# A change to a kernel

A Trainium2 kernel in raw Bass. Each change is traced through the code before it is run; then its result is given, and at the end why.

## The inputs

From the reference program:

~~~python
kernel_name = 'mk_flamingo_gated_d2_seqx_r8_a7bb2d'
~~~

The reference program's inputs, by name, type and shape:

~~~text
x: float32 [64, 64, 256]
ctx_2048: float32 [64, 64, 256]
g_xattn: float32 [2]
g_ffn: float32 [2]
L0_xattn_q_w: float32 [256, 2048]
L0_xattn_q_b: float32 [2048]
L0_xattn_k_w: float32 [256, 2048]
L0_xattn_k_b: float32 [2048]
L0_xattn_v_w: float32 [256, 2048]
L0_xattn_v_b: float32 [2048]
L0_xattn_ki_w: float32 [256, 2048]
L0_xattn_ki_b: float32 [2048]
L0_xattn_vi_w: float32 [256, 2048]
L0_xattn_vi_b: float32 [2048]
L0_xattn_o_w: float32 [2048, 256]
L0_xattn_o_b: float32 [256]
L0_xattn_nq_s: float32 [2048]
L0_xattn_nkt_s: float32 [2048]
L0_xattn_nki_s: float32 [2048]
L0_ffn_W: float32 [256, 256]
L0_ffn_b: float32 [256]
L0_ffn_lora_A: float32 [8, 16, 256]
L0_ffn_lora_B: float32 [8, 256, 16]
L0_ffn_gate_w: float32 [8, 256]
L0_ffn_gate_b: float32 [8]
L1_ffn_A: float32 [8, 64, 256]
L1_ffn_Bw: float32 [8, 256, 64]
L1_ffn_Wg: float32 [8, 256]
~~~

## The kernel

This version passes the check below. Parts that the changes do not touch are left out, as marked.

~~~python
from contextlib import ExitStack
import concourse.bass as bass
from concourse import mybir
F32 = mybir.dt.float32
F32R = mybir.dt.float32r
I32 = mybir.dt.int32
ALU = mybir.AluOpType
ACT = mybir.ActivationFunctionType
AXX = mybir.AxisListType.X
P = 128
BATCH, SEQ, D = 64, 64, 256
H, HD = 16, 128
INNER = H * HD
DC = D // P
NT = 4
GT = NT * P
NG = BATCH * SEQ // GT
# ... lines 18 to 24 left out
class Signal:
    def __init__(self, sem, per):
        self.sem, self.per = sem, per
    def wait(self, eng, g, i):
        value = g * self.per + (i + 1)
        if isinstance(g, int) and value <= 0:
            return
        eng.wait_ge(self.sem, value)
class Chain:
    def __init__(self, eng, sem):
        self.eng, self.sem, self.base, self.n = eng, sem, 0, 0
    def start(self, base):
        self.base, self.n = base, 0
    def mark(self, ins):
        self.n += 1
        ins.then_inc(self.sem, 1)
    def wait(self):
        self.eng.wait_ge(self.sem, self.base + self.n)
    def link(self, ins):
        self.mark(ins)
        self.wait()
# ... lines 46 to 50 left out
        chain.link(dve.scalar_tensor_tensor(out=t, in0=t, scalar=-0.5, in1=v, op0=ALU.mult, op1=ALU.mult))
        chain.link(dve.scalar_tensor_tensor(out=y, in0=t, scalar=1.5, in1=y, op0=ALU.add, op1=ALU.mult))
def moments(dve, chain, mean, var_eps, t, stats):
    chain.mark(dve.tensor_tensor(mean, stats[:, :, 1], stats[:, :, 4], ALU.add))
    chain.mark(dve.tensor_tensor(t, stats[:, :, 1], stats[:, :, 4], ALU.subtract))
    chain.link(dve.tensor_tensor(var_eps, stats[:, :, 2], stats[:, :, 5], ALU.add))
    chain.mark(dve.tensor_scalar(mean, mean, 0.5, None, ALU.mult))
    chain.link(dve.tensor_tensor(t, t, t, ALU.mult))
    chain.link(dve.scalar_tensor_tensor(out=t, in0=t, scalar=0.25 * D, in1=var_eps, op0=ALU.mult, op1=ALU.add))
    chain.link(dve.tensor_scalar(var_eps, t, 1.0 / D, LN_EPS, ALU.mult, ALU.add))
def identity(pool, sem, ident):
    pool.memset(ident, 0.0).then_inc(sem, 1)
    pool.wait_ge(sem, 1)
    pool.affine_select(out=ident, in_=ident, compare_op=ALU.not_equal, fill=1.0, base=0,
# ... lines 65 to 72 stand in the diff
        def sb(name, shape, dt=F32):
            return stack.enter_context(nc.sbuf_tensor(name, shape, dt))
        def sem(name):
            return stack.enter_context(nc.semaphore(name))
        def signal(name, per):
            return Signal(sem(name), per)
        w_hi = {n: sb(f"{n}_hi", [P, DC, INNER], F32R) for n in "qkv"}
# ... lines 80 to 87 stand in the diff
        qscale = sb("qscale", [P, H])
        qbias = sb("qbias", [P, H])
        tg = sb("tg", [P, 2])
        obias = sb("obias", [P, D])
        xin = sb("xin", [P, NT, D])
        cin = sb("cin", [P, NT, D])
# ... lines 94 to 96 left out
        rstd = sb("rstd", [P, NT])
        nt_t = sb("nt_t", [P, NT])
        sums = sb("sums", [P, 2 * NT])
# ... lines 100 to 124 stand in the diff
        prob = sb("prob", [P, NT, SEQ])
        rr = sb("rr", [P, NT, SEQ])
        pt = sb("pt", [P, NT, P])
        ao_hi = sb("ao_hi", [P, GT], F32R)
        ao_lo = sb("ao_lo", [P, GT], F32R)
        diag = sb("diag", [P, NT, P])
        xres = sb("xres", [P, NT, D])
        banks = [stack.enter_context(nc.psum_tensor(f"bank{i}", [P, 512], F32)) for i in range(8)]
        o_ps, pj_ps, at_ps, pv_ps, tr_ps, gr_ps = banks[0:2], banks[2:4], banks[4], banks[5], banks[6], banks[7]
        s_ident = sem("s_ident")
        s_ones = sem("s_ones")
        s_vec = sem("s_vec")
# ... lines 137 to 143 stand in the diff
        s_prepev = sem("s_prepev")
        s_ptzero = sem("s_ptzero")
        s_chain = sem("s_chain")
# ... lines 147 to 153 left out
        tr_read = signal("tr_read", NT)
        gr_full = signal("gr_full", NT)
        gr_read = signal("gr_read", NT)
        diag_ready = signal("diag_ready", 1)
        rk_full = signal("rk_full", 1)
        rr_ready = signal("rr_ready", 1)
        split_hi = signal("split_hi", 2)
        split_lo = signal("split_lo", 2)
        pj_full = signal("pj_full", 3 * H)
        pj_read = signal("pj_read", 3 * H)
        qk_full = signal("qk_full", H)
        l_ready = signal("l_ready", H)
        e_ready = signal("e_ready", H)
        p_ready = signal("p_ready", H)
        pt_full = signal("pt_full", H)
        pt_ready = signal("pt_ready", H)
        pv_full = signal("pv_full", H)
        ao_hi_ready = signal("ao_hi_ready", H)
        ao_ready = signal("ao_ready", H)
# ... lines 173 to 178 stand in the diff
                half = slice(c * H // 2, (c + 1) * H // 2)
# ... lines 180 to 185 stand in the diff
            src = {"q": q_w, "k": ki_w, "v": vi_w}
            def load_inputs(g):
                at = g if isinstance(g, int) else bass.ds(g, 1)
                def view(t):
                    return t[at] if isinstance(g, int) else t[at].rearrange("g p t d -> p (g t) d")
                gr_read.wait(sp, g, -1)
                sp.dma_start(xin[:, :, :], view(x_t)).then_inc(xin_in.sem, 16)
                sp.dma_start(cin[:, :, :], view(c_t)).then_inc(cin_in.sem, 16)
# ... lines 194 to 208 stand in the diff
                at = g if isinstance(g, int) else bass.ds(g, 1)
                def view(t):
                    return t[at] if isinstance(g, int) else t[at].rearrange("g p t d -> p (g t) d")
                if not last:
# ... lines 213 to 219 stand in the diff
                sp.dma_start(view(x1_dram), xres[:, :, :]).then_inc(x1_out.sem, 16)
            group(0, False)
            with sp.Fori(1, NG - 1) as g:
                group(g, False)
            group(NG - 1, True)
            x1_out.wait(sp, NG - 1, 15)
        @block.gpsimd
        def _(pool):
            identity(pool, s_ident, ident[:, :])
# ... lines 229 to 235 stand in the diff
            def group(g):
                xres_in.wait(pool, g, 15)
                pool.tensor_tensor(xres[:, :, :], xres[:, :, :],
                                   obias[:, :].unsqueeze(1).to_broadcast([P, NT, D]),
                                   ALU.add).then_inc(xres_ready.sem, 1)
            group(0)
            with pool.Fori(1, NG) as g:
                group(g)
        @block.scalar
        def _(act):
# ... lines 246 to 253 stand in the diff
                               tr_ps[:, 0:D].rearrange("p (c n) -> p c n", c=DC), ACT.Copy)
                act.activation(cs[:, :, t * P:(t + 1) * P],
                               tr_ps[:, D:2 * D].rearrange("p (c n) -> p c n", c=DC), ACT.Copy).then_inc(tr_read.sem, 1)
            def split(g):
# ... lines 258 to 264 stand in the diff
            def attn_hi(g, h):
                pv_full.wait(act, g, h)
                act.activation(ao_hi[:, :], pv_ps[:, :], ACT.Identity,
                               bias=vecs[:, 4 * H + h % H:4 * H + h % H + 1]).then_inc(ao_hi_ready.sem, 1)
            def exps(g, h):
                l_ready.wait(act, g, h)
                act.activation(expo[:, :, :], logit[:, :, :], ACT.Exp).then_inc(e_ready.sem, 1)
            def project(g, h, j):
# ... lines 273 to 299 stand in the diff
                transposed(0, t)
            for i in range(4, len(NAMES)):
                high_part(i)
            split(0)
            for h in range(H):
                step(0, h, True, False)
            split(1)
            with act.Fori(1, NG - 1) as g:
# ... lines 308 to 314 stand in the diff
            def three(out, lhs, rhs, start, stop, **kw):
                pairs = [(0, 0), (0, 1), (1, 0)]
                for n, (a, b) in enumerate(pairs):
                    last = pe.matmul(out, lhs[a], rhs[b], start=start and n == 0, stop=stop and n == 2, **kw)
# ... lines 319 to 359 stand in the diff
                    rr_ready.wait(pe, g, -1)
                for s, src in enumerate((xin, cin)):
                    for c in range(DC):
# ... lines 363 to 390 stand in the diff
                                     v_sb[:, (h // 2) % 2, t, (h % 2) * HD:(h % 2 + 1) * HD],
                                     pt[:, t, :], start=True, stop=True)
# ... lines 393 to 404 stand in the diff
                if h % H == 0:
                    x1_ready.wait(pe, g + h // H, -1)
                for t in range(NT):
                    s = slice(t * P, (t + 1) * P)
                    last = three(o_ps[t // 2][:, (t % 2) * D:(t % 2 + 1) * D], (ao_hi[:, s], ao_lo[:, s]),
                                 (wo_hi[:, h % H, :], wo_lo[:, h % H, :]),
                                 start=h % H == 0 and t % 2 == 0, stop=h % H == H - 1, skip_group_check=True)
                last.then_inc(o_full.sem, 1)
            def bank_for(g, u):
# ... lines 414 to 422 stand in the diff
                    s = slice(t * P, (t + 1) * P)
                    for c in range(DC):
                        last = three(b[:, i * 2 * HD:(i + 1) * 2 * HD], (ct_hi[:, c, s], ct_lo[:, c, s]),
                                     (w_hi["v"][:, c, pair], w_lo["v"][:, c, pair]), start=c == 0, stop=c == DC - 1)
# ... lines 427 to 476 stand in the diff
            chain = Chain(dve, s_chain)
            use = [0]
# ... lines 479 to 537 stand in the diff
                rsqrt(dve, chain, rqk[:, :], nqk_t[:, :], sums_b[:, :])
                for t in range(NT):
                    last = dve.tensor_scalar(diag[:, t, :], ident[:, :], rqk[:, NT + t:NT + t + 1], None, ALU.mult)
                last.then_inc(diag_ready.sem, 1)
            def score_factors(g):
                rk_full.wait(dve, g, 0)
                for t in range(NT):
                    for b in range(2):
                        rows = slice(b * SEQ, (b + 1) * SEQ)
                        last = dve.tensor_scalar(rr[rows, t, :], tr_ps[rows, t * P + b * SEQ:t * P + (b + 1) * SEQ],
                                                 rqk[rows, t:t + 1], float(HD) ** -0.5, ALU.mult, ALU.mult)
                last.then_inc(rr_ready.sem, 1)
            def split(g):
                for n, (lo, hi, src) in enumerate(((ct_lo, ct_hi, cs), (xt_lo, xt_hi, xs))):
                    split_hi.wait(dve, g, n)
                    dve.tensor_tensor(lo[:, :, :], src[:, :, :], hi[:, :, :].bitcast(F32),
                                      ALU.subtract).then_inc(split_lo.sem, 1)
            def prob_copy(g, h):
                pt_full.wait(dve, g, h)
                for q in range(2):
                    for b in range(2):
                        src = at_ps[q * SEQ:(q + 1) * SEQ, 0:2 * P].rearrange("p (t s) -> p t s", t=2)
                        last = dve.tensor_copy(pt[b * SEQ:(b + 1) * SEQ, q::2, b * SEQ:(b + 1) * SEQ],
                                               src[:, :, b * SEQ:(b + 1) * SEQ])
                last.then_inc(pt_ready.sem, 1)
            def attn_lo(g, h):
                v = 4 * H + h % H
                ao_hi_ready.wait(dve, g, h)
# ... lines 566 to 579 stand in the diff
                dve.tensor_tensor(prob[:, :, :], expo[:, :, :], rinv[:, :].unsqueeze(2).to_broadcast([P, NT, SEQ]),
                                  ALU.mult).then_inc(p_ready.sem, 1)
            def residual(g):
                o_full.wait(dve, g, H - 1)
                xres_ready.wait(dve, g, 0)
                for i in range(2):
                    rows = xres[:, 2 * i:2 * i + 2, :].rearrange("p t d -> p (t d)")
                    last = dve.scalar_tensor_tensor(out=rows, in0=o_ps[i][:, :], scalar=tg[:, 0:1], in1=rows,
# ... lines 588 to 636 stand in the diff
    CHAIN_PER = 97
    c_t = ctx.rearrange("b s d -> (b s) d").rearrange("(g t p) d -> g p t d", g=NG, p=P)
    out_t = out.rearrange("b s d -> (b s) d").rearrange("(g t p) d -> g p t d", g=NG, p=P)
# ... lines 640 to 642 left out
    with ExitStack() as stack:
        def sb(name, shape, dt=F32):
            return stack.enter_context(nc.sbuf_tensor(name, shape, dt))
        def sem(name):
            return stack.enter_context(nc.semaphore(name))
# ... lines 648 to 663 left out
        ident = sb("ident2", [P, P])
        tg = sb("tg2", [P, 4])
# ... lines 666 to 690 left out
        cin = sb("cin2", [P, NT, D])
# ... lines 692 to 702 left out
        banks = [stack.enter_context(nc.psum_tensor(f"ban2k{i}", [P, 512], F32)) for i in range(8)]
        s_ident = sem("s_ident2")
        s_const = sem("s_const")
        s_raw = sem("s_rawin")
        s_gate = sem("s_gate2")
        s_tanh = sem("s_tanh2")
        s_scaled = sem("s_scaled")
        s_prep = sem("s_prep2")
        s_prep_hi = sem("s_prep_hi")
        s_prep_lo = sem("s_prep_lo")
        s_chain = sem("s_chain2")
# ... lines 714 to 755 left out
        def _(sp):
            def at(t, g):
                return t[g] if isinstance(g, int) else t[bass.ds(g, 1)].rearrange("g p t d -> p (g t) d")
            def load_x1(g):
                x2_ready.wait(sp, g - 1, 1)
                sp.dma_start(x1[:, :, :], at(x1_dram, g)).then_inc(x1_in.sem, 16)
            def load_ctx(g):
                x3_ready.wait(sp, g - 1, 1)
                sp.dma_start(cin[:, :, :], at(c_t, g)).then_inc(cin_in.sem, 16)
            def store(g):
                y_ready.wait(sp, g, 1)
                sp.dma_start(at(out_t, g), x3[:, :, :]).then_inc(out_sent.sem, 16)
            load_x1(0)
            sp.dma_start(raw_w0[:, :, :], w0.rearrange("(c p) d -> p c d", p=P)).then_inc(s_raw, 16)
            sp.dma_start(raw_a0[:, :], lora_a.rearrange("e r d -> (e r) d")).then_inc(s_raw, 16)
            sp.dma_start(raw_g[:, 0, :], gate_w).then_inc(s_raw, 16)
            sp.dma_start(raw_g[:, 1, :], wg1).then_inc(s_raw, 16)
# ... lines 773 to 781 left out
            out_sent.wait(sp, NG - 1, 15)
        @block.gpsimd
        def _(pool):
            pool.dma_start(tg[:, 0:2], g_xattn.partition_broadcast(P)).then_inc(s_gate, 16)
            pool.dma_start(tg[:, 2:4], g_ffn.partition_broadcast(P)).then_inc(s_gate, 16)
# ... lines 787 to 792 left out
            def group(g):
                xn1_ready.wait(pool, g, 0)
                pool.tensor_tensor(x1[:, :, :], x1[:, :, :], bias0[:, :].unsqueeze(1).to_broadcast([P, NT, D]),
                                   ALU.add).then_inc(x1b_ready.sem, 1)
# ... lines 797 to 818 left out
        def _(act):
            for o in range(2):
                act.dma_start(raw_b0[:, o, :, :], lora_b[:, o * P:(o + 1) * P, :].rearrange("e p r -> p e r")).then_inc(s_raw, 16)
                act.dma_start(raw_b1[:, o, :, :], b1[:, o * P:(o + 1) * P, :].rearrange("e p r -> p e r")).then_inc(s_raw, 16)
            act.dma_start(raw_a1[:, :, :], a1.rearrange("e r d -> (e r) d").rearrange("(c p) d -> p c d", p=P)).then_inc(s_raw, 16)
            act.wait_ge(s_gate, 64)
            act.activation(tg[:, :], tg[:, :], ACT.Tanh).then_inc(s_tanh, 1)
            for u, (_, parts) in enumerate(prep_uses()):
                act.wait_ge(s_prep, u + 1)
# ... lines 828 to 830 left out
            def copies(g, name, dst, ready):
                for i in range(2):
                    full[name].wait(act, g, i)
                    act.activation(dst[:, :, 2 * i * P:2 * (i + 1) * P].rearrange("p c (t n) -> p t c n", t=2),
                                   bank_of(name, i)[:, :].rearrange("p (t c n) -> p t c n", t=2, c=DC),
                                   ACT.Copy).then_inc(ready.sem, 1)
            def stage(name, g):
# ... lines 838 to 846 left out
                elif name == "xa":
                    for i in range(2):
                        full[name].wait(act, g, i)
                        act.activation(xa[:, 2 * i:2 * i + 2, :],
                                       bank_of(name, i)[:, 0:2 * (C0 + E0)].rearrange("p (t n) -> p t n", t=2)[:, :, 0:C0],
                                       ACT.Copy).then_inc(xa_ready.sem, 1)
                    gap_ready.wait(act, g, 0)
                    act.activation(gexp[:, :], best[:, :], ACT.Exp).then_inc(gexp_ready.sem, 1)
                elif name == "xg":
                    full[name].wait(act, g, 0)
                    act.activation(xgt[0][:, :], bank_of(name, 0)[:, :], ACT.Copy).then_inc(xgt_hi_ready.sem, 1)
# ... lines 858 to 862 left out
                elif name == "hm":
                    for t in range(NT):
                        full[name].wait(act, g, t)
                        act.activation(hmt[0][:, t, :, :].rearrange("p k n -> p (k n)"), bank_of(name, t)[:, :],
                                       ACT.Copy).then_inc(hmt_hi_ready.sem, 1)
# ... lines 868 to 877 left out
        def _(pe):
# ... lines 879 to 883 left out
            pe.wait_ge(s_ident, IDENT_READY)
            pe.wait_ge(s_raw, 9 * 16)
            for u, (blocks, _) in enumerate(prep_uses()):
                for src, rows, at in blocks:
                    last = pe.transpose(banks[u][:, at:at + rows], src, ident[0:rows, 0:rows])
                last.then_inc(s_prep, 1)
# ... lines 890 to 899 left out
            def stage(name, g, i, parts, before):
                def bank(j):
                    return take(i, parts, before, name, j)
# ... lines 903 to 1014 left out
        def _(dve):
            chain = Chain(dve, s_chain)
            dve.wait_ge(s_tanh, 1)
            dve.tensor_scalar(bias0[:, :], bias0[:, :], tg[:, 2:3], None, ALU.mult).then_inc(s_scaled, 1)
# ... lines 1019 to 1028 left out
            def layernorm(src, dst, ready):
                for t in range(NT):
                    chain.mark(dve.bn_stats(stats[:, t, :], src[:, t, :]))
                chain.wait()
                moments(dve, chain, mean[:, :], var_eps[:, :], ntmp[:, :], stats)
                rsqrt(dve, chain, rstd[:, :], ntmp[:, :], var_eps[:, :])
                for t in range(NT):
                    last = dve.tensor_scalar(dst[:, t, :], src[:, t, :], mean[:, t:t + 1], rstd[:, t:t + 1],
                                             ALU.subtract, ALU.mult)
                last.then_inc(ready.sem, 1)
            def low_parts(g, name, parts, hi_ready, ready):
                for j in range(2):
                    hi_ready.wait(dve, g, j)
                    hi, lo = [h[:, :, 2 * j * P:2 * (j + 1) * P].rearrange("p c (t n) -> p t c n", t=2) for h in parts]
                    dve.tensor_tensor(lo, bank_of(name, j)[:, :].rearrange("p (t c n) -> p t c n", t=2, c=DC),
                                      hi.bitcast(F32), ALU.subtract).then_inc(ready.sem, 1)
# ... lines 1045 to 1050 left out
            def stage(name, g):
# ... lines 1052 to 1059 left out
                elif name == "xa":
                    for j in range(2):
                        xa_ready.wait(dve, g, j)
                        src = bank_of(name, j)[:, 0:2 * (C0 + E0)].rearrange("p (t n) -> p t n", t=2)[:, :, C0:C0 + E0]
# ... lines 1064 to 1130 left out
                elif name == "hm":
                    for t in range(NT):
                        hmt_hi_ready.wait(dve, g, t)
                        hi, lo = [h[:, t, :, :].rearrange("p k n -> p (k n)") for h in hmt]
# ... lines 1135 to 1187 left out
~~~

## The check

Each version is built for the chip and then run in the instruction-level simulator with its race detector on. The run must end, and the outputs must be finite and agree with the reference within bounds. A version can fail by a data race, a semaphore race, a deadlock, NaN or inf, wrong values, a read of memory that it has not written, or a refusal by the build. The simulator fills memory that was never written with NaN and refuses most reads of bytes that still belong to an earlier tile. The race detector takes semaphore waits and drains, with what follows from them, as order. Queue order serves between TensorE's matmuls and transposes, except in the row-tile case below; on another engine it does not order a compute instruction's write after an earlier compute instruction's read, whatever the distance. It also counts as data races, when nothing orders them, two engines on one PSUM bank and 32-partition quadrant, reads included; two matmuls from different row tiles of one tiling mode into one bank and quadrant; and two Pool instructions in which different Q7 cores both read or both write the same 16 partitions, the cores being counted from each operand's start partition. A wait on an engine's compute instruction covers its earlier compute instructions. Most reads of SBUF or PSUM bytes last written under another tensor's name are refused, padding included.

## Change 1, to the kernel above

~~~diff
--- before.py
+++ after.py
@@ -65,8 +65,13 @@
                        pattern=[[-1, P]], channel_multiplier=1).then_inc(sem, 1)
 IDENT_READY = 2
 def first_attention(nc, x, ctx, g_xattn, q_w, q_b, ki_w, ki_b, vi_w, vi_b, o_w, o_b, nq_s, nki_s, x1_dram):
-    CHAIN_PER = 112
-    EARLY_PER = 12
+    CHAIN_PER = 100
+    PREP_USES = 2 + 2 * 10
+    PREP_BANKS = 6
+    RAW_SLOTS = 3
+    BSQ_READY = 2
+    ATT_LAG, OUT_LAG = 3, 4
+    LN_STEP, TR_STEP, GRAM_STEP = 7, 9, 10
     x_t = x.rearrange("b s d -> (b s) d").rearrange("(g t p) d -> g p t d", g=NG, p=P)
     c_t = ctx.rearrange("b s d -> (b s) d").rearrange("(g t p) d -> g p t d", g=NG, p=P)
     with ExitStack() as stack:
@@ -80,8 +85,9 @@
         w_lo = {n: sb(f"{n}_lo", [P, DC, INNER], F32R) for n in "qkv"}
         wo_hi = sb("wo_hi", [P, H, D], F32R)
         wo_lo = sb("wo_lo", [P, H, D], F32R)
-        gram = sb("gram", [P, 2, DC, D])
-        gram_row = sb("gram_row", [P, 2, D + 2])
+        gram = sb("gram", [P, 2, DC, D + 1])
+        bsq = sb("bsq", [P, 2, H])
+        beta = sb("beta", [P, 2])
         ident = sb("ident", [P, P])
         ones = sb("ones", [P, P])
         vecs = sb("vecs", [P, 5 * H])
@@ -100,25 +106,23 @@
         sums_b = sb("sums_b", [P, 2 * NT])
         rqk = sb("rqk", [P, 2 * NT])
         nqk_t = sb("nqk_t", [P, 2 * NT])
-        gram_t = sb("gram_t", [P, D])
-        gram_j = sb("gram_j", [P, D])
+        gram_j = sb("gram_j", [P, 2, D])
         xs = sb("xs", [P, DC, GT])
         cs = sb("cs", [P, DC, GT])
         rmax = sb("rmax", [P, NT])
         rsum = sb("rsum", [P, NT])
         rinv = sb("rinv", [P, NT])
         prep = ExitStack()
-        raw = [prep.enter_context(nc.sbuf_tensor(f"raw{i}", [P, INNER], F32)) for i in range(2)]
+        raw = [prep.enter_context(nc.sbuf_tensor(f"raw{i}", [P, INNER], F32)) for i in range(RAW_SLOTS)]
         wt = prep.enter_context(nc.sbuf_tensor("wt", [P, H, D + 1], F32))
         vrow = prep.enter_context(nc.sbuf_tensor("vrow", [5 * H, HD], F32))
-        urow = prep.enter_context(nc.sbuf_tensor("urow", [1, D + 1], F32))
         prep.close()
         xt_hi = sb("xt_hi", [P, DC, GT], F32R)
         xt_lo = sb("xt_lo", [P, DC, GT], F32R)
         ct_hi = sb("ct_hi", [P, DC, GT], F32R)
         ct_lo = sb("ct_lo", [P, DC, GT], F32R)
         q_sb = sb("q_sb", [P, GT])
-        k_sb = sb("k_sb", [P, GT])
+        k_sb = sb("k_sb", [P, 2, GT])
         v_sb = sb("v_sb", [P, 2, NT, 2 * HD])
         logit = sb("logit", [P, NT, SEQ])
         expo = sb("expo", [P, NT, SEQ])
@@ -137,7 +141,7 @@
         s_gate = sem("s_gate")
         s_obias = sem("s_obias")
         s_tanh = sem("s_tanh")
-        s_raw = [sem("s_raw0"), sem("s_raw1")]
+        s_raw = [sem(f"s_raw{i}") for i in range(RAW_SLOTS)]
         s_whi = sem("s_whi")
         s_wlo = sem("s_wlo")
         s_prep = sem("s_prep")
@@ -173,6 +177,10 @@
         o_full = signal("o_full", H)
         x1_ready = signal("x1_ready", 1)
         NAMES = [("q", 0), ("q", 1), ("k", 0), ("k", 1), ("v", 0), ("v", 1), ("o", 0), ("o", 1)]
+        def tr_use(n, c, f):
+            return 2 + 10 * n + 4 * c + f
+        def raw_in(eng, i):
+            eng.wait_ge(s_raw[i % RAW_SLOTS], 16 * (i // RAW_SLOTS + 1))
         def weight_parts(i):
             n, c = NAMES[i]
             if n == "o":
@@ -180,6 +188,8 @@
                 return (wo_hi[:, half, :].rearrange("p h d -> p (h d)"),
                         wo_lo[:, half, :].rearrange("p h d -> p (h d)"))
             return w_hi[n][:, c, :], w_lo[n][:, c, :]
+        def live(h, first):
+            return h < H and (h >= 0 or not first)
         block = stack.enter_context(nc.Block())
         @block.sync
         def _(sp):
@@ -194,15 +204,17 @@
             for j, v in enumerate((q_b, nq_s, nki_s, ki_b, vi_b)):
                 sp.dma_start(vrow[j * H:(j + 1) * H, :], v.rearrange("(h d) -> h d", h=H)).then_inc(s_vec, 16)
             for i, (n, c) in enumerate(NAMES):
-                if i >= 2:
-                    sp.wait_ge(s_wlo, i - 1)
-                    if i - 2 < 4:
-                        sp.wait_ge(s_prep, 1 + EARLY_PER * ((i - 2) // 2) + 4 * ((i - 2) % 2) + 4)
+                slot = i % RAW_SLOTS
+                if i >= RAW_SLOTS:
+                    before = i - RAW_SLOTS
+                    sp.wait_ge(s_wlo, before + 1)
+                    if before < 4:
+                        sp.wait_ge(s_prep, 1 + tr_use(before // 2, before % 2, 3))
                 if n == "o":
                     half = o_w.rearrange("(h p) d -> p h d", h=H)[:, c * H // 2:(c + 1) * H // 2, :]
-                    sp.dma_start(raw[i % 2][:, :].rearrange("p (h d) -> p h d", d=D), half).then_inc(s_raw[i % 2], 16)
+                    sp.dma_start(raw[slot][:, :].rearrange("p (h d) -> p h d", d=D), half).then_inc(s_raw[slot], 16)
                 else:
-                    sp.dma_start(raw[i % 2][:, :], src[n][c * P:(c + 1) * P, :]).then_inc(s_raw[i % 2], 16)
+                    sp.dma_start(raw[slot][:, :], src[n][c * P:(c + 1) * P, :]).then_inc(s_raw[slot], 16)
                 if i == 1:
                     load_inputs(0)
             def group(g, last):
@@ -213,7 +225,7 @@
                     load_inputs(g + 1)
                 x1_out.wait(sp, g - 1, 15)
                 if isinstance(g, int) and g == 0:
-                    sp.wait_ge(s_prepev, 1 + 2 * EARLY_PER)
+                    sp.wait_ge(s_prepev, PREP_USES)
                     sp.wait_ge(s_wlo, 8)
                 sp.dma_start(xres[:, :, :], view(x_t)).then_inc(xres_in.sem, 16)
                 x1_ready.wait(sp, g, 0)
@@ -229,7 +241,7 @@
             pool.memset(ones[:, :], 1.0).then_inc(s_ones, 1)
             pool.dma_start(tg[:, :], g_xattn.partition_broadcast(P)).then_inc(s_gate, 16)
             pool.dma_start(obias[:, :], o_b.partition_broadcast(P)).then_inc(s_gate, 16)
-            pool.wait_ge(s_prepev, 1 + 2 * EARLY_PER)
+            pool.wait_ge(s_prepev, PREP_USES)
             pool.wait_ge(s_wlo, 8)
             pool.memset(pt[:, :, :], 0.0).then_inc(s_ptzero, 1)
             pool.wait_ge(s_obias, 1)
@@ -246,8 +258,8 @@
             act.wait_ge(s_gate, 32)
             act.activation(tg[:, :], tg[:, :], ACT.Tanh).then_inc(s_tanh, 1)
             def high_part(i):
-                act.wait_ge(s_raw[i % 2], 16 * (i // 2 + 1))
-                act.activation(weight_parts(i)[0], raw[i % 2][:, :], ACT.Copy).then_inc(s_whi, 1)
+                raw_in(act, i)
+                act.activation(weight_parts(i)[0], raw[i % RAW_SLOTS][:, :], ACT.Copy).then_inc(s_whi, 1)
             def transposed(g, t):
                 tr_full.wait(act, g, t)
                 act.activation(xs[:, :, t * P:(t + 1) * P],
@@ -258,7 +270,7 @@
                 tr_read.wait(act, g, NT - 1)
                 if isinstance(g, int) and g == 0:
                     act.wait_ge(s_wlo, 8)
-                    act.wait_ge(s_prepev, 1 + 2 * EARLY_PER)
+                    act.wait_ge(s_prepev, PREP_USES)
                 pj_full.wait(act, g, -1)
                 act.activation(ct_hi[:, :, :], cs[:, :, :], ACT.Copy).then_inc(split_hi.sem, 1)
                 act.activation(xt_hi[:, :, :], xs[:, :, :], ACT.Copy).then_inc(split_hi.sem, 1)
@@ -273,27 +285,30 @@
                 pj_full.wait(act, g, 3 * h + j)
                 bank = pj_ps[(3 * h + j) % 2]
                 if j == 0:
+                    act.activation(k_sb[:, h % 2, :], bank[:, :], ACT.Identity,
+                                   bias=vecs[:, 3 * H + h:3 * H + h + 1]).then_inc(pj_read.sem, 1)
+                elif j == 1:
                     t = 2 * (h % 2)
                     act.activation(v_sb[:, (h // 2) % 2, t:t + 2, :],
                                    bank[:, :].rearrange("p (t n) -> p t n", t=2), ACT.Copy).then_inc(pj_read.sem, 1)
-                elif j == 1:
-                    act.activation(k_sb[:, :], bank[:, :], ACT.Identity,
-                                   bias=vecs[:, 3 * H + h:3 * H + h + 1]).then_inc(pj_read.sem, 1)
                 else:
                     act.activation(q_sb[:, :], bank[:, :], ACT.Identity, scale=qscale[:, h:h + 1],
                                    bias=qbias[:, h:h + 1]).then_inc(pj_read.sem, 1)
             def step(g, h, first, last):
-                if h >= 2 or not first:
-                    attn_hi(g, h - 2)
+                if 0 < h < H:
+                    project(g, h, 0)
+                if live(h - ATT_LAG, first):
+                    attn_hi(g, h - ATT_LAG)
+                if h == 0:
+                    project(g, h, 0)
                 if h < H:
-                    project(g, h, 0)
-                if (h >= 1 or not first) and h - 1 < H:
+                    project(g, h, 1)
+                if live(h - 1, first):
                     exps(g, h - 1)
                 if h < H:
-                    project(g, h, 1)
                     project(g, h, 2)
-                if not last and 8 <= h < 8 + NT:
-                    transposed(g + 1, h - 8)
+                if not last and TR_STEP <= h < TR_STEP + NT:
+                    transposed(g + 1, h - TR_STEP)
             for i in range(4):
                 high_part(i)
             for t in range(NT):
@@ -308,7 +323,7 @@
                 for h in range(H):
                     step(g, h, False, False)
                 split(g + 1)
-            for h in range(H + 2):
+            for h in range(H + ATT_LAG):
                 step(NG - 1, h, False, True)
         @block.tensor
         def _(pe):
@@ -319,41 +334,36 @@
                 return last
             use = [0]
             def bank():
-                if use[0] >= 8:
-                    pe.wait_ge(s_prepev, use[0] - 7)
+                if use[0] >= PREP_BANKS:
+                    pe.wait_ge(s_prepev, use[0] - PREP_BANKS + 1)
                 use[0] += 1
-                return banks[(use[0] - 1) % 8]
-            pe.wait_ge(s_ident, IDENT_READY)
-            pe.wait_ge(s_vec, 80)
-            pe.transpose(bank()[:, 0:5 * H], vrow[:, :], ident[0:5 * H, 0:5 * H]).then_inc(s_prep, 1)
-            for n in range(2):
+                return banks[(use[0] - 1) % PREP_BANKS]
+            def turn_weight(n):
                 for c in range(DC):
                     i = 2 * n + c
-                    pe.wait_ge(s_raw[i % 2], 16 * (i // 2 + 1))
+                    raw_in(pe, i)
                     for f in range(4):
+                        assert use[0] == tr_use(n, c, f)
                         b = bank()
                         for j in range(4):
                             h = 4 * f + j
-                            last = pe.transpose(b[:, j * P:(j + 1) * P], raw[i % 2][:, h * P:(h + 1) * P], ident[:, :])
+                            last = pe.transpose(b[:, j * P:(j + 1) * P], raw[i % RAW_SLOTS][:, h * P:(h + 1) * P],
+                                                ident[:, :])
                         last.then_inc(s_prep, 1)
-                pe.wait_ge(s_prepev, 1 + EARLY_PER * n + 8)
+            def gram_matrix(n):
+                pe.wait_ge(s_prepev, tr_use(n, DC - 1, 3) + 1)
                 for c in range(DC):
                     b = bank()
                     for h in range(H):
-                        last = pe.matmul(b[:, 0:D], wt[:, h, c * P:(c + 1) * P], wt[:, h, 0:D],
+                        last = pe.matmul(b[:, c * P:D + 1], wt[:, h, c * P:(c + 1) * P], wt[:, h, c * P:D + 1],
                                          start=h == 0, stop=h == H - 1)
                     last.then_inc(s_prep, 1)
-                b = bank()
-                for h in range(H):
-                    v = (0, 3)[n] * H + h
-                    last = pe.matmul(b[0:1, 0:D + 1], vecs[:, v:v + 1], wt[:, h, :], start=h == 0, stop=h == H - 1)
-                last.then_inc(s_prep, 1)
-                b = bank()
-                pe.wait_ge(s_prepev, 1 + EARLY_PER * n + 11)
-                pe.wait_ge(s_ones, 1)
-                pe.matmul(b[:, 0:D + 1], ones[0:1, :], urow[:, :], start=True, stop=True).then_inc(s_prep, 1)
             def transposes(g, t):
                 tr_read.wait(pe, g, t - 1)
+                if isinstance(g, int) and g == 0:
+                    pass
+                elif t > 0:
+                    gr_read.wait(pe, g, t - 1)
                 if t == 0:
                     xn_ready.wait(pe, g, 0)
                     cin_in.wait(pe, g, 15)
@@ -363,28 +373,28 @@
                         last = pe.transpose(tr_ps[:, (2 * s + c) * P:(2 * s + c + 1) * P],
                                             src[:, t, c * P:(c + 1) * P], ident[:, :])
                 last.then_inc(tr_full.sem, 1)
-            def gram_products(g, t):
-                tr_read.wait(pe, g, t)
+            def gram_products(g, t, transposed):
+                tr_read.wait(pe, g, transposed)
                 gr_read.wait(pe, g, t - 1)
-                for n, src in enumerate((xs, cs)):
+                for n, (b, src) in enumerate(((gr_ps, xs), (tr_ps, cs))):
                     for c in range(DC):
-                        last = pe.matmul(gr_ps[:, n * D:(n + 1) * D], src[:, c, t * P:(t + 1) * P],
-                                         gram[:, n, c, :], start=c == 0, stop=c == DC - 1)
+                        last = pe.matmul(b[:, c * P:D + 1], src[:, c, t * P:(t + 1) * P],
+                                         gram[:, n, c, c * P:D + 1], start=c == 0, stop=c == DC - 1)
                 last.then_inc(gr_full.sem, 1)
             def norms(g):
-                tr_read.wait(pe, g, NT - 1)
                 diag_ready.wait(pe, g, 0)
                 pe.matmul(tr_ps[:, :], ones[:, :], diag[:, :, :].rearrange("p t n -> p (t n)"),
                           start=True, stop=True).then_inc(rk_full.sem, 1)
             def prob_transpose(g, h):
                 p_ready.wait(pe, g, h)
+                l_ready.wait(pe, g, min(h + 1, H - 1))
                 for q in range(2):
                     last = pe.transpose(at_ps[:, q * P:(q + 1) * P],
                                         prob[:, 2 * q:2 * q + 2, :].rearrange("p t l -> p (t l)"), ident[:, :])
                 last.then_inc(pt_full.sem, 1)
             def attend(g, h):
                 pt_ready.wait(pe, g, h)
-                pj_read.wait(pe, g, 3 * (h + 1 - h % 2))
+                pj_read.wait(pe, g, 3 * (h + 1 - h % 2) + 1)
                 ao_ready.wait(pe, g, h - 1)
                 for t in range(NT):
                     last = pe.matmul(pv_ps[:, t * P:(t + 1) * P],
@@ -393,12 +403,12 @@
                 last.then_inc(pv_full.sem, 1)
             def scores(g, h):
                 pj_read.wait(pe, g, 3 * h + 2)
-                pt_ready.wait(pe, g, h - 1)
+                pt_ready.wait(pe, g, h + 1 - ATT_LAG)
                 for t in range(NT):
                     for b in range(2):
                         s = slice(t * P + b * SEQ, t * P + (b + 1) * SEQ)
                         last = pe.matmul(at_ps[b * SEQ:(b + 1) * SEQ, t * SEQ:(t + 1) * SEQ],
-                                         q_sb[:, s], k_sb[:, s], start=True, stop=True)
+                                         q_sb[:, s], k_sb[:, h % 2, s], start=True, stop=True)
                 last.then_inc(qk_full.sem, 1)
             def output(g, h):
                 ao_ready.wait(pe, g, h)
@@ -414,9 +424,7 @@
                 pj_read.wait(pe, g, u - 2)
                 return pj_ps[u % 2]
             def values(g, h):
-                b = bank_for(g, 3 * h)
-                if h == 0:
-                    split_lo.wait(pe, g, 0)
+                b = bank_for(g, 3 * h + 1)
                 pair = slice((h - h % 2) * HD, (h - h % 2 + 2) * HD)
                 for i in range(2):
                     t = 2 * (h % 2) + i
@@ -427,50 +435,64 @@
                 last.then_inc(pj_full.sem, 1)
             def project(g, h, j):
                 b = bank_for(g, 3 * h + j)
-                n, hi, lo = (("k", ct_hi, ct_lo), ("q", xt_hi, xt_lo))[j - 1]
+                n, hi, lo = ("k", ct_hi, ct_lo) if j == 0 else ("q", xt_hi, xt_lo)
                 if h == 0:
-                    split_lo.wait(pe, g, j - 1)
+                    split_lo.wait(pe, g, j // 2)
                 cols = slice(h * HD, (h + 1) * HD)
                 for c in range(DC):
                     last = three(b[:, :], (w_hi[n][:, c, cols], w_lo[n][:, c, cols]), (hi[:, c, :], lo[:, c, :]),
                                  start=c == 0, stop=c == DC - 1)
                 last.then_inc(pj_full.sem, 1)
             def step(g, h, first, last):
-                if h >= 2 or not first:
-                    if h - 2 < H:
-                        prob_transpose(g, h - 2)
-                if h >= 3 or not first:
-                    output(g, h - 3)
-                if h >= 2 or not first:
-                    if h - 2 < H:
-                        attend(g, h - 2)
-                if (h >= 1 or not first) and h - 1 < H:
+                if live(h - ATT_LAG, first):
+                    prob_transpose(g, h - ATT_LAG)
+                if live(h - OUT_LAG, first):
+                    output(g, h - OUT_LAG)
+                if 0 < h < H:
+                    project(g, h, 0)
+                if live(h - ATT_LAG, first):
+                    attend(g, h - ATT_LAG)
+                if live(h - 1, first):
                     scores(g, h - 1)
+                if h == 0:
+                    project(g, h, 0)
+                if not last and GRAM_STEP <= h < GRAM_STEP + NT:
+                    gram_products(g + 1, h - GRAM_STEP, h - GRAM_STEP)
                 if h < H:
                     values(g, h)
-                    project(g, h, 1)
                     project(g, h, 2)
                 if not last:
-                    if 8 <= h < 8 + NT:
-                        transposes(g + 1, h - 8)
-                    if 9 <= h < 9 + NT:
-                        gram_products(g + 1, h - 9)
+                    if TR_STEP <= h < TR_STEP + NT:
+                        transposes(g + 1, h - TR_STEP)
                     if h == H - 1:
                         norms(g + 1)
-            pe.wait_ge(s_prepev, 1 + 2 * EARLY_PER)
+            pe.wait_ge(s_ident, IDENT_READY)
+            pe.wait_ge(s_vec, 80)
+            pe.transpose(bank()[:, 0:5 * H], vrow[:, :], ident[0:5 * H, 0:5 * H]).then_inc(s_prep, 1)
+            pe.wait_ge(s_ones, 1)
+            pe.wait_ge(s_chain, BSQ_READY)
+            pe.matmul(bank()[:, 0:2 * H], ones[:, :], bsq[:, :, :].rearrange("p n h -> p (n h)"),
+                      start=True, stop=True).then_inc(s_prep, 1)
+            turn_weight(0)
+            gram_matrix(0)
+            turn_weight(1)
             for t in range(NT):
                 transposes(0, t)
-                gram_products(0, t)
-            norms(0)
+            gram_matrix(1)
+            pe.wait_ge(s_prepev, PREP_USES)
+            for t in range(NT):
+                gram_products(0, t, NT - 1)
             pe.wait_ge(s_wlo, len(NAMES))
             for h in range(H):
-                if h == 2:
+                if h == ATT_LAG:
                     pe.wait_ge(s_ptzero, 1)
                 step(0, h, True, False)
+                if h == 0:
+                    norms(0)
             with pe.Fori(1, NG - 1) as g:
                 for h in range(H):
                     step(g, h, False, False)
-            for h in range(H + 3):
+            for h in range(H + OUT_LAG):
                 step(NG - 1, h, False, True)
         @block.vector
         def _(dve):
@@ -479,59 +501,49 @@
             def prepared():
                 use[0] += 1
                 dve.wait_ge(s_prep, use[0])
-                return banks[(use[0] - 1) % 8]
+                return banks[(use[0] - 1) % PREP_BANKS]
             def low_part(i):
                 hi, lo = weight_parts(i)
                 dve.wait_ge(s_whi, i + 1)
-                dve.tensor_tensor(lo, raw[i % 2][:, :], hi.bitcast(F32), ALU.subtract).then_inc(s_wlo, 1)
-            dve.tensor_copy(vecs[:, :], prepared()[:, 0:5 * H]).then_inc(s_prepev, 1)
-            dve.wait_ge(s_prepev, 1)
-            chain.link(dve.tensor_tensor(qscale[:, :], vecs[:, H:2 * H], vecs[:, 2 * H:3 * H], ALU.mult))
-            chain.mark(dve.tensor_tensor(qbias[:, :], vecs[:, 0:H], qscale[:, :], ALU.mult))
-            dve.wait_ge(s_tanh, 1)
-            dve.tensor_scalar(obias[:, :], obias[:, :], tg[:, 0:1], None, ALU.mult).then_inc(s_obias, 1)
-            for n in range(2):
+                dve.tensor_tensor(lo, raw[i % RAW_SLOTS][:, :], hi.bitcast(F32), ALU.subtract).then_inc(s_wlo, 1)
+            def weight_copies(n):
                 v = (0, 3)[n] * H
-                chain.link(dve.tensor_copy(wt[:, :, D:D + 1], vecs[:, v:v + H].unsqueeze(2)))
+                dve.tensor_copy(wt[:, :, D:D + 1], vecs[:, v:v + H].unsqueeze(2))
                 for c in range(DC):
-                    low_part(2 * n + c)
                     for f in range(4):
                         dve.tensor_copy(wt[:, 4 * f:4 * f + 4, c * P:(c + 1) * P],
                                         prepared()[:, :].rearrange("p (h n) -> p h n", h=4)).then_inc(s_prepev, 1)
-                for c in range(DC):
-                    dve.tensor_copy(gram[:, n, c, :], prepared()[:, 0:D]).then_inc(s_prepev, 1)
-                dve.tensor_copy(urow[:, :], prepared()[0:1, 0:D + 1]).then_inc(s_prepev, 1)
+            def gram_copies(n):
                 b = prepared()
-                dve.tensor_scalar(gram_row[:, n, 0:D], b[:, 0:D], 2.0, None, ALU.mult)
-                dve.tensor_copy(gram_row[:, n, D:D + 1], b[:, D:D + 1]).then_inc(s_prepev, 1)
-            dve.wait_ge(s_prepev, 1 + 2 * EARLY_PER)
+                dve.tensor_copy(gram[:, n, 0, 0:P], b[:, 0:P])
+                dve.tensor_scalar(gram[:, n, 0, P:D + 1], b[:, P:D + 1], 2.0, None, ALU.mult).then_inc(s_prepev, 1)
+                b = prepared()
+                dve.tensor_copy(gram[:, n, 1, P:D], b[:, P:D])
+                dve.tensor_scalar(gram[:, n, 1, D:D + 1], b[:, D:D + 1], 2.0, None, ALU.mult).then_inc(s_prepev, 1)
             def tile_stats(g, t):
                 if t == 0:
                     xin_in.wait(dve, g, 15)
                 chain.mark(dve.bn_stats(stats[:, t, :], xin[:, t, :]))
-            def layernorm(g):
+            def tile_scales(g):
                 chain.wait()
                 moments(dve, chain, mean[:, :], var_eps[:, :], nt_t[:, :], stats)
                 rsqrt(dve, chain, rstd[:, :], nt_t[:, :], var_eps[:, :])
+            def normalise(g):
                 for t in range(NT):
                     last = dve.tensor_scalar(xin[:, t, :], xin[:, t, :], mean[:, t:t + 1], rstd[:, t:t + 1],
                                              ALU.subtract, ALU.mult)
                 last.then_inc(xn_ready.sem, 1)
             def gram_sums(g, t):
                 gr_full.wait(dve, g, t)
-                for n, src in enumerate((xin, cin)):
-                    chain.link(dve.tensor_tensor(gram_t[:, :], gr_ps[:, n * D:(n + 1) * D],
-                                                 gram_row[:, n, 0:D], ALU.add))
-                    last = dve.tensor_tensor_reduce(gram_j[:, :], gram_t[:, :], src[:, t, :], 1.0, 0.0, ALU.mult,
+                for n, (b, src) in enumerate(((gr_ps, xin), (tr_ps, cin))):
+                    last = dve.tensor_tensor_reduce(gram_j[:, n, :], b[:, 0:D], src[:, t, :], 1.0, b[:, D:D + 1], ALU.mult,
                                                     ALU.add, sums[:, n * NT + t:n * NT + t + 1])
-                    if n == 0:
-                        chain.link(last)
                 last.then_inc(gr_read.sem, 1)
             def norm_factors(g):
                 gr_read.wait(dve, g, NT - 1)
                 for n in range(2):
                     half = slice(n * NT, (n + 1) * NT)
-                    chain.mark(dve.tensor_scalar(sums_b[:, half], sums[:, half], gram_row[:, n, D:D + 1],
+                    chain.mark(dve.tensor_scalar(sums_b[:, half], sums[:, half], beta[:, n:n + 1],
                                                  1.0 / INNER, ALU.add, ALU.mult))
                 chain.wait()
                 chain.link(dve.tensor_scalar(sums_b[:, :], sums_b[:, :], RMS_EPS, None, ALU.add))
@@ -566,14 +578,17 @@
                 dve.scalar_tensor_tensor(out=ao_lo[:, :], in0=pv_ps[:, :], scalar=vecs[:, v:v + 1],
                                          in1=ao_hi[:, :].bitcast(F32), op0=ALU.add,
                                          op1=ALU.subtract).then_inc(ao_ready.sem, 1)
-            def softmax(g, h):
+            def logits(g, h):
                 qk_full.wait(dve, g, h)
+                if h == 0:
+                    rr_ready.wait(dve, g, 0)
                 chain.link(dve.tensor_tensor(logit[:, :, :], at_ps[:, 0:NT * SEQ].rearrange("p (t l) -> p t l", t=NT),
                                              rr[:, :, :], ALU.mult))
                 chain.link(dve.tensor_reduce(rmax[:, :], logit[:, :, :], AXX, ALU.max))
                 dve.tensor_tensor(logit[:, :, :], logit[:, :, :],
                                   rmax[:, :].unsqueeze(2).to_broadcast([P, NT, SEQ]),
                                   ALU.subtract).then_inc(l_ready.sem, 1)
+            def probabilities(g, h):
                 e_ready.wait(dve, g, h)
                 chain.link(dve.tensor_reduce(rsum[:, :], expo[:, :, :], AXX, ALU.add))
                 chain.link(dve.reciprocal(rinv[:, :], rsum[:, :]))
@@ -588,49 +603,73 @@
                                                     op0=ALU.mult, op1=ALU.add)
                 last.then_inc(x1_ready.sem, 1)
             def step(g, h, first, last):
-                if h >= 2 or not first:
-                    if h - 2 < H:
-                        prob_copy(g, h - 2)
-                        attn_lo(g, h - 2)
-                if (h >= 1 or not first) and h - 1 < H:
-                    softmax(g, h - 1)
+                if live(h - ATT_LAG, first):
+                    prob_copy(g, h - ATT_LAG)
                 if h == 0 and not first:
+                    split(g)
+                if live(h - 2, first):
+                    probabilities(g, h - 2)
+                if live(h - ATT_LAG, first):
+                    attn_lo(g, h - ATT_LAG)
+                if live(h - 1, first):
+                    logits(g, h - 1)
+                if h == 0:
                     score_factors(g)
-                if h == 2 and not first:
+                if h == OUT_LAG - 1 and not first:
                     residual(g - 1)
                 if not last:
-                    if 3 <= h < 3 + NT:
-                        tile_stats(g + 1, h - 3)
-                    if h == 7:
-                        layernorm(g + 1)
-                    if 9 <= h < 9 + NT:
-                        gram_sums(g + 1, h - 9)
-                    if h == 13:
+                    if LN_STEP - NT <= h < LN_STEP:
+                        tile_stats(g + 1, h - LN_STEP + NT)
+                    if h == LN_STEP:
+                        tile_scales(g + 1)
+                    if h == LN_STEP + 1:
+                        normalise(g + 1)
+                    if GRAM_STEP <= h < GRAM_STEP + NT:
+                        gram_sums(g + 1, h - GRAM_STEP)
+                    if h == GRAM_STEP + NT:
                         norm_factors(g + 1)
+            dve.tensor_copy(vecs[:, :], prepared()[:, 0:5 * H]).then_inc(s_prepev, 1)
+            dve.wait_ge(s_prepev, 1)
+            chain.mark(dve.tensor_tensor(bsq[:, 0, :], vecs[:, 0:H], vecs[:, 0:H], ALU.mult))
+            chain.mark(dve.tensor_tensor(bsq[:, 1, :], vecs[:, 3 * H:4 * H], vecs[:, 3 * H:4 * H], ALU.mult))
+            assert chain.n == BSQ_READY
+            chain.link(dve.tensor_tensor(qscale[:, :], vecs[:, H:2 * H], vecs[:, 2 * H:3 * H], ALU.mult))
+            chain.mark(dve.tensor_tensor(qbias[:, :], vecs[:, 0:H], qscale[:, :], ALU.mult))
+            dve.tensor_reduce(beta[:, :], prepared()[:, 0:2 * H].rearrange("p (n h) -> p n h", n=2), AXX,
+                              ALU.add).then_inc(s_prepev, 1)
+            weight_copies(0)
+            low_part(0)
+            low_part(1)
             for t in range(NT):
                 tile_stats(0, t)
-            layernorm(0)
+            tile_scales(0)
+            normalise(0)
+            gram_copies(0)
+            weight_copies(1)
+            for i in range(2, 6):
+                low_part(i)
+            gram_copies(1)
+            dve.wait_ge(s_prepev, PREP_USES)
+            dve.wait_ge(s_tanh, 1)
+            dve.tensor_scalar(obias[:, :], obias[:, :], tg[:, 0:1], None, ALU.mult).then_inc(s_obias, 1)
+            low_part(6)
             for t in range(NT):
                 gram_sums(0, t)
             norm_factors(0)
-            score_factors(0)
-            for i in range(4, len(NAMES)):
-                low_part(i)
+            low_part(7)
             split(0)
             for h in range(H):
-                if h == 2:
+                if h == ATT_LAG:
                     dve.wait_ge(s_ptzero, 1)
                 step(0, h, True, False)
             done = chain.n
             with dve.Fori(1, NG - 1) as g:
                 chain.start(done + (g - 1) * CHAIN_PER)
-                split(g)
                 for h in range(H):
                     step(g, h, False, False)
                 assert chain.n == CHAIN_PER, chain.n
             chain.start(done + (NG - 2) * CHAIN_PER)
-            split(NG - 1)
-            for h in range(H + 2):
+            for h in range(H + ATT_LAG):
                 step(NG - 1, h, False, True)
             residual(NG - 1)
 def remaining_layers(nc, x1_dram, ctx, g_xattn, g_ffn, w0, b0, lora_a, lora_b, gate_w, gate_b, a1, b1, wg1, out):
~~~

### Trace

1. Hunks, in order.
- Constants: CHAIN_PER 100, PREP_USES 22, six prep banks, three raw slots, lags 3 and 4, steps 7, 9 and 10.
- SBUF: gram gets 257 columns; bsq and beta are new; gram_row, gram_t and urow go; gram_j and k_sb double; raw has three slots.
- s_raw becomes three semaphores; helpers tr_use, raw_in and live appear.
- SP: reload waits, and PREP_USES waits on SP, Pool and ACT.
- ACT: k is projected as j=0, v as j=1; attn_hi has lag 3.
- PE: bank ring of six, triangular gram, the c half of gram_products in tr_ps, new at_ps waits, new step order and preamble.
- DVE: gram_copies, a PSUM initial value in tensor_tensor_reduce, softmax cut into logits and probabilities, new preamble.

2. Does CHAIN_PER agree? The old 112 is 4 stats + 7 moments + 12 gram + 3 norm + 64 softmax + 2R, so the unseen rsqrt has R=11. The new total is 4+7+3+64+22=100. `assert chain.n == CHAIN_PER` holds.

3. Prep numbering. Use 0 is vrow and use 1 is bsq. tr_use(0,0,0)=2 through tr_use(0,1,3)=9, gram 10 and 11, then 12..19, gram 20 and 21. DVE evicts 1, 1, 8, 2, 8, 2 = 22. `bank()` at use 6 waits for prepev 1, the eviction of use 0; at use 21 it waits for 16, use 15 in the same bank 3. gram_matrix waits for 10 and 20, all copies into wt. weight_copies(1) overwrites wt only after gram_copies(0) has waited s_prep 12, so the gram matmuls have read it.

4. `pe.wait_ge(s_chain, BSQ_READY)`: only DVE increments s_chain, and the first two marks are the two bsq writes. The matmul of ones and bsq puts per-head sums on all partitions; the reduce over h gives beta [P,2]. norm_factors reads beta after DVE's own wait for prepev 22.

5. Raw ring. Load 3 (slot 0) waits wlo 1 and prep 6, which is uses 0..5. Load 5 waits wlo 3 and prep 16; load 6 waits wlo 4 and prep 20; load 7 waits wlo 5. wlo implies the ACT read through `s_whi`. Can it lock? low_part(0) follows weight_copies(0), which needs raw 0 and 1 only. PE's turn_weight(1) needs load 3, hence low_part(0), already issued. low_part(4) needs high_part(4), after transposed(0,3), after PE's transposes, after turn_weight(1), whose evictions come before low_part(2). gram_copies(1) then meets gram_matrix(1). No cycle.

6. Overlay. raw occupies 0..24576, wt to 41024, vrow to 41536. New names: xt/ct parts to 16384, q_sb to 18432, k_sb to 22528, v_sb to 30720, logit, expo, prob and rr to 34816, pt to 36864, ao to 40960, diag to 43008. diag touches wt's end and vrow; norm_factors(0) writes it after prepev 22, when PE has finished both. low_part(7) reads raw1, and ct_lo is written there later: DVE waits split_hi, which ACT gives after wlo 8. Every new name is written before it is read. Growth outside is about 3 KiB against roughly 9 KiB of room.

7. Arithmetic of the gram. gram holds G00, 2·G01 and 2·Wb in chunk 0, G11 and 2·Wb in chunk 1. The products give x0G00, 2x0G01+x1G11, and 2x·Wb in column 256. The c=1 matmul accumulates on columns 128..256, whose bits c=0 set after its bank clear. The dot with x plus column 256 plus beta is the full squared norm. Reading `b[:, D:D+1]` beside `b[:, 0:D]`: the Trainium skill's PSUM page allows VectorE one PSUM tensor input and does not count pointer scalars. Whether the builder takes an operand for the initial value is not shown.

8. tr_ps now has three users. At h=9 transposes(g+1,0) runs; at h=10 gram_products(0) comes before transposes(1), which waits gr_read(0). So PE writes after DVE's read, and ACT's transposed(1) cannot meet DVE's gram_sums(0) in the bank. gram_products waits tr_read(t), so ACT has read. Group 0 does all four transposes first and waits tr_read for tile 3. The removed tr_read wait in norms is implied: diag_ready follows gr_read of tile 3, which follows those waits. Transposes(g+1,0) against score_factors(g) rests on `rr_ready.wait(pe, g, -1)`, whose guarding line is not printed.

9. at_ps. Step h has prob_transpose(h-3), then scores(h-1), which waits pt_ready(h-3). The next transpose(h-2) waits l_ready(h-1). For head -1 at step 2, min(0,15)=0 gives l_ready(g,0), the scores just made; on the last group, heads 13, 14, 15 wait 14, 15, 15. What of scores(0,1), with no transpose before it and pt_ready value 0? It waits pj_read index 5, which ACT gives in project(0,1,2), after exps(0,0) has waited l_ready(0,0). DVE has read the bank.

10. SBUF reuse. logit(h-1) is written after probabilities(h-2) waited e_ready. expo is rewritten by exps(h-1) only after l_ready(h-1), behind DVE's earlier read. prob(h-2) is written after prob_copy(h-3) waited pt_full. k_sb[h%2] was last read by scores(h-2), a step before PE's project(h,0). q_sb is rewritten after pj_full(3h+2), behind scores(h-1). v_sb slot 0 is refilled at head 4 behind attend(1) in the same PE step; at group wrap, values(0) is behind attend(13). Index -3 gives 3·(-4)+... = -8+... ; set right: 3·(-3)+1=-8, that is 40=3·13+1, the right increment.

11. gram_j is rewritten at t+1 after gr_full(t+1), which PE gives after gr_read(t). rmax is covered by e_ready, and rinv by later chain waits. rr is rewritten at step 0 after logits(g,-1) was linked, and logits(g,0) waits rr_ready.

12. Deadlock at group wrap. PE step 0: transpose(13), output(12), attend(13), scores(15), then project(g,0,0) waiting for split_lo. DVE step 0: prob_copy(13), split(g), probabilities(14), attn_lo(13), logits(15). ACT issued split before the step, then attn_hi(13) before project 0. Nothing waits forward. In group 0, norms(0) follows step(0,0), which needs only ACT and split; DVE's score_factors(0) then gets rk_full. residual(g-1) at step 3 meets output(g,-1) at PE step 3, and output(g,0) at step 4 waits x1_ready.

13. Drains: PE runs H+4 steps, ACT and DVE H+3, so heads reach 15 everywhere.

14. Nothing found breaks an order or a value. The riskiest new access is the cs half of the gram in tr_ps, closed by `gr_read.wait(pe, g, t - 1)` in transposes. What remains is the builder's view of the PSUM initial value and the uneven accumulation columns. The forecast is a pass.

Verdict before the run: it passes the check (chance of passing: 84 in 100).

### Result

The version passed the check.

## Why change 1 passed

A near version failed with a data race:

~~~text
PsumBankConflict: PSUM bank conflict (core 0): PE WRITE(bank4) and the earlier DVE READ(bank4) both use PSUM bank 4, partitions 0-31, and nothing orders them: the earlier instruction is DVE instruction #118 and engine PE is only synchronized with DVE instructions through #117.
Prior Instruction I-4402 : DVE TensorTensor wait:S[qk_full]>=2 out=[dt.float32@logit_set:[[256, 128], [1, 256]]] in=[dt.float32@bank4_set:[[512, 128], [1, 256]], dt.float32@rr_set:[[256, 128], [1, 256]]] op=AluOpType.mult  update:S[s_chain]++1
[cut]
~~~

From that version to this one:

~~~diff
--- before.py
+++ after.py
@@ -388,4 +388,5 @@
             def prob_transpose(g, h):
                 p_ready.wait(pe, g, h)
+                l_ready.wait(pe, g, min(h + 1, H - 1))
                 for q in range(2):
                     last = pe.transpose(at_ps[:, q * P:(q + 1) * P],
~~~

The easiest place to break was `at_ps` (bank4), which carries both the scores that DVE reads and the `prob` transposes that PE writes. With `ATT_LAG` 3, PE issues `scores(0, 1)` in step 2 and `prob_transpose(0, 0)` in step 3. DVE's step 2 runs `probabilities(g, h - 2)` before `logits(g, h - 1)`. So `p_ready` for head 0 fires one DVE instruction before the read of head 1's scores.

The near version's message shows this gap. The read waits `qk_full` for 2 (0·16 + 1 + 1), which is `logits(0, 1)`. It is DVE #118, while PE is synchronized only through #117, likely the multiply that increments `p_ready`. The PE write is likely `prob_transpose(0, 0)`; its instruction is cut from the print.

The differing line, `l_ready.wait(pe, g, min(h + 1, H - 1))`, waits there for `l_ready` 2. That increment stands after the bank read, itself closed by `chain.link`.

The rule is in the check and in the skill's PSUM page: two engines on one bank and quadrant need an order, reads included. `scores` is ordered by `pt_ready.wait(pe, g, h + 1 - ATT_LAG)`, except `scores(0, 0)` and `scores(0, 1)`, where that wait returns at once: for the first, `pe.wait_ge(s_prepev, PREP_USES)` covers the preparation's reads of the bank, and for the second `pj_read` gives the order, as step 9 says.

On a chip. No chip run of this version is shown, and a pass in the simulator leaves that open.

The trace in hindsight. The forecast was right. Step 9 decided it, with the `l_ready` wait and correct head numbers, though step 14 named the gram half in `tr_ps` as the riskiest access instead.

Step 6 is false at "Growth outside is about 3 KiB". Outside the overlay the buffers shrink: +16 for `gram`, +128 `bsq`, +8 `beta`, -2064 `gram_row`, `gram_j` and `gram_t` cancelling, thus -1912 bytes. `k_sb` adds 2048 in the overlay, a net 136. Its "roughly 9 KiB of room" rests on left-out lines.

Step 8 is false at "whose guarding line is not printed": the guard is `if t == 0:`, printed at the end of the diff hunk.

The pass settles the doubts of steps 7 and 14, the PSUM initial value and the uneven accumulation columns, for build and simulator.

To carry over. When a pipeline lag is raised or a stage is split so that two uses of one PSUM bank alternate, check that the wait before each overwrite covers the latest read of the bank, not only the readiness of the new data.
